# A change to a kernel

A Trainium2 kernel in raw Bass. Each change is traced through the code before it is run; then its result is given, and at the end why.

## The inputs

From the reference program:

~~~python
kernel_name = 'mk_decoder_preln_d1_seqx_r4_e64f81'
~~~

The reference program's inputs, by name, type and shape:

~~~text
x: float32 [8, 256, 512]
ctx_2048: float32 [8, 256, 512]
L0_attn_Wq: float32 [512, 512]
L0_attn_Wk: float32 [512, 128]
L0_attn_Wv: float32 [512, 128]
L0_attn_Wo: float32 [512, 512]
L0_xattn_ssm_kernel: float32 [32, 512]
L0_xattn_D: float32 [32]
L0_ffn_w_gate: float32 [2048, 512]
L0_ffn_w_up: float32 [2048, 512]
L0_ffn_w_down: float32 [512, 2048]
L0_ffn_subln_weight: float32 [2048]
~~~

## The kernel

This version passes the check below. Parts that the changes do not touch are left out, as marked.

~~~python
from contextlib import ExitStack
import concourse.bass as bass
from concourse import mybir
ALU = mybir.AluOpType
ACT = mybir.ActivationFunctionType
AX = mybir.AxisListType
BF16 = mybir.dt.bfloat16
F32 = mybir.dt.float32
I32 = mybir.dt.int32
P = 128
B, T, C = 8, 256, 512
TT = T // P
CK = C // P
HKV, G, DH = 4, 4, 32
HQ = HKV * G
NV = TT * HKV
H2, HD = 32, 8
L = C
LB = L // P
PAIRS = HD * (HD + 1) // 2
KROW = 640
FF = 2048
NT = B * TT
WCH = 12
LN_EPS, RMS_EPS, SUB_EPS, Q_EPS = 1e-5, 1.1920929e-07, 1e-6, 1e-5
RSQRT_GUESS = float(0x5F3759DF)
MAGIC = 12582912.0
def pair_at(i):
    return i * HD - i * (i - 1) // 2
class Signal:
    def __init__(self, sem, per):
        self.sem, self.per = sem, per
    def at(self, turn, n):
        return turn * self.per + n
def wait(eng, signal, turn, n):
    eng.wait_ge(signal.sem, signal.at(turn, n))
def apart(eng):
    eng.nop(nofuse=True)
def spread(ap, n):
    return ap[:, :, None].broadcast_to([ap.shape[0], ap.shape[1], n])
def attention(nc, ctx, m, x, wq, wv, wo, ssm, dskip, wall, krows):
    def sb(name, shape, dt=F32):
        return ctx.enter_context(nc.sbuf_tensor(name, shape, dt))
    def sig(name, per=1):
        return Signal(ctx.enter_context(nc.semaphore(name)), per)
# ... lines 46 to 50 left out
    xn, xt = sb("xn", [P, TT, C]), sb("xt", [P, CK, T])
# ... lines 52 to 64 left out
    S, TB, MB = m.ps[:, 0:4, :], m.ps[:, 4:6, :], m.ps[:, 6:8, :]
# ... lines 66 to 82 left out
    def _(sp):
        xv = x.rearrange("b (t p) c -> p (b t) c", p=P)
        sp.dma_start(m.x[:, 0:TT, :], xv[:, 0:TT, :]).then_inc(d_x0.sem, 16)
        sp.dma_start(wq_s[:], wq.rearrange("(k p) n -> p k n", p=P)).then_inc(d_w.sem, 16)
        sp.dma_start(wv_s[:], wv.rearrange("(k p) n -> p k n", p=P)).then_inc(d_w.sem, 16)
        sp.dma_start(m.x[:, TT:, :], xv[:, TT:, :]).then_inc(d_x.sem, 16)
        sp.dma_start(kp[:, P - 1:P - 1 + L], ssm).then_inc(d_k.sem, 16)
        sp.dma_start(dk[:], dskip.rearrange("(h o) -> h o", o=1)).then_inc(d_k.sem, 16)
        sp.dma_start(wo_s[:], wo.rearrange("(k p) n -> p k n", p=P)).then_inc(d_w.sem, 16)
        sp.wait_ge(c_kp.sem, 1)
        sp.wait_ge(c_pad.sem, 2)
        sp.dma_start(krows[:, :], kp[:]).then_inc(d_kp.sem, 16)
        for r in range(2):
            sp.dma_start(wst[:, r, :], wall[r]).then_inc(d_ws[r].sem, 16)
        with sp.Fori(2, 7) as i:
            for r in range(2):
                wait(sp, s_abs, i - 2, r + 1)
                sp.dma_start(wst[:, r, :], wall[bass.ds((i - 1) * 2 + r, 1)].rearrange("o p n -> (o p) n")
                             ).then_inc(d_ws[r].sem, 16)
        sp.wait_ge(d_kp.sem, 16)
    @block.tensor
    def _(pe):
        def a_front(i, first):
            for t in range(TT):
                wait(pe, s_xn, i, t + 1)
                if not first:
                    if isinstance(i, int) and i == 1:
                        wait(pe, s_qte, 0, 2)
                    else:
                        wait(pe, s_q2e, i - 2, t + 1)
                for k in range(CK):
                    mm = pe.transpose(TB[:, t, k * P:(k + 1) * P], xn[:, t, k * P:(k + 1) * P], m.ident[:])
                mm.then_inc(s_xt.sem, 1)
        def a_qv(i, first):
            wait(pe, s_xte, i, 2)
            if first:
                pe.wait_ge(d_w.sem, 48)
            for t in range(TT):
                for k in range(CK):
                    mm = pe.matmul(TB[:, 0, t * P:(t + 1) * P], xt[:, k, t * P:(t + 1) * P], wv_s[:, k, :],
                                   start=(k == 0), stop=(k == CK - 1))
            mm.then_inc(s_v.sem, 1)
            for t in range(TT):
                for k in range(CK):
                    mm = pe.matmul(MB[:, t, :], xt[:, k, t * P:(t + 1) * P], wq_s[:, k, :],
                                   start=(k == 0), stop=(k == CK - 1))
                mm.then_inc(s_q.sem, 1)
        def a_back(i):
            for t in range(TT):
                wait(pe, s_qn, i, t + 1)
                if t == 0:
                    wait(pe, s_vn, i, 1)
                for k in range(CK):
                    mm = pe.transpose(TB[:, t, k * P:(k + 1) * P], qn[:, t, k * P:(k + 1) * P], m.ident[:])
                mm.then_inc(s_qt.sem, 1)
            for t in range(TT):
                mm = pe.transpose(MB[:, 0, t * P:(t + 1) * P], vn[:, t, :], m.ident[:])
            mm.then_inc(s_ktp.sem, 1)
        def scores(i):
            wait(pe, s_qte, i, 2)
            wait(pe, s_kte, i, 1)
            for n in range(16):
                s, gp, kv = n // 8, n // 4 % 2, n % 4
                if n >= 2:
                    wait(pe, s_e, i, n - 1)
                pe.matmul(S[:, n % 2, :], kt[:, kv, s * P:(s + 1) * P], qt[:, 2 * gp:2 * gp + 2, :],
                          start=True, stop=True).then_inc(s_sc.sem, 1)
        def q2_transpose(i, has_next=True):
            for t in range(TT):
                wait(pe, s_xn2, i, t + 1)
                if has_next:
                    wait(pe, s_qte, i + 1, t + 1)
                else:
                    wait(pe, s_q2e, i - 1, t + 1)
                for k in range(CK):
                    mm = pe.transpose(TB[:, t, k * P:(k + 1) * P], xn2[:, t, k * P:(k + 1) * P], m.ident[:])
                mm.then_inc(s_q2t.sem, 1)
        def pv(i):
            wait(pe, s_e, i, 16)
            wait(pe, s_vo, i, 1)
            for first, sig_ in ((0, s_den), (2, s_pv)):
                for gp in range(2):
                    for s in range(TT):
                        for kv in range(HKV):
                            mm = pe.matmul(S[kv * DH:(kv + 1) * DH, first + gp, :],
                                           vo[:, s, kv * DH:(kv + 1) * DH] if first else m.ones[:, 0:DH],
                                           pt[:, s, kv, gp * C:(gp + 1) * C],
                                           start=(s == 0), stop=(s == TT - 1))
                    mm.then_inc(sig_.sem, 1)
        def project(i):
            for t in range(TT):
                wait(pe, s_y, i, 2)
                for k in range(CK):
                    mm = pe.matmul(S[:, 2 + t, :], yt[:, k, t * P:(t + 1) * P], wo_s[:, k, :],
                                   start=(k == 0), stop=(k == CK - 1))
                mm.then_inc(s_wo.sem, 1)
        def turn(i, has_prev=True, has_next=True):
            scores(i)
            if has_prev:
                q2_transpose(i - 1)
            if has_next:
                a_front(i + 1, False)
            pv(i)
            if has_next:
                a_qv(i + 1, False)
            project(i)
            if has_next:
                a_back(i + 1)
# ... lines 191 to 194 left out
        turn(0, has_prev=False)
# ... lines 196 to 200 left out
    def _(act):
        def a_front(i):
            for t in range(TT):
                wait(act, s_xt, i, t + 1)
                act.copy(xt[:, :, t * P:(t + 1) * P], TB[:, t, :].rearrange("p (k t) -> p k t", k=CK)
                         ).then_inc(s_xte.sem, 1)
            wait(act, s_v, i, 1)
            act.activation(sq[:, 0:TT * P], TB[:, 0, 0:TT * P], ACT.Square).then_inc(s_sq.sem, 1)
            act.copy(vn.rearrange("p t n -> p (t n)"), TB[:, 0, 0:TT * P]).then_inc(s_vn.sem, 1)
            for t in range(TT):
                wait(act, s_q, i, t + 1)
                act.activation(sq[:, TT * P + t * C:TT * P + (t + 1) * C], MB[:, t, :], ACT.Square
                               ).then_inc(s_sq.sem, 1)
        def a_back(i):
            wait(act, s_ktp, i, 1)
            for kv in range(HKV):
                r = slice(kv * DH, (kv + 1) * DH)
                last = act.copy(kt[r, kv, :], MB[r, 0, 0:T])
            last.then_inc(s_kte.sem, 1)
        def exponentials(i):
            for n in range(16):
                s, gp, kv = n // 8, n // 4 % 2, n % 4
                wait(act, s_sc, i, n + 1)
                c = s * HKV + kv
                act.activation(pt[:, s, kv, gp * C:(gp + 1) * C], S[:, n % 2, :],
                               ACT.Exp, scale=rqk[:, c:c + 1]).then_inc(s_e.sem, 1)
        def q2_out(i):
            for t in range(TT):
                wait(act, s_q2t, i, t + 1)
                act.copy(m.qo.rearrange("p l b n -> p l (b n)")[:, :, bass.ds(i * T + t * P, P)],
                         TB[:, t, :].rearrange("p (k t) -> p k t", k=CK)).then_inc(s_q2e.sem, 1)
        def project(i, has_prev):
            for t in range(TT):
                wait(act, s_wo, i, t + 1)
                if t == 0 and has_prev:
                    wait(act, s_sso, i - 1, 2)
                elif t == 1:
                    wait(act, s_sso, i, 1)
                act.activation(osq[:], S[:, 2 + t, :], ACT.Square, accum_out=sso[:, t:t + 1]
                               ).then_inc(s_sso.sem, 1)
        def weight_sums(i):
            for r in range(2):
                act.wait_ge(d_ws[r].sem, i * 16)
                act.activation(wst[:, r, :], wst[:, r, :], ACT.Abs,
                               accum_out=m.wabs[:, bass.ds((i - 1) * 2 + r, 1)]).then_inc(s_abs.sem, 1)
        def turn(i, has_prev=True, has_next=True, middle=False):
            exponentials(i)
            if has_prev:
                q2_out(i - 1)
            if has_next:
                a_front(i + 1)
            project(i, has_prev)
            if has_next:
                a_back(i + 1)
            if middle:
                weight_sums(i)
# ... lines 257 to 259 left out
        turn(0, has_prev=False)
# ... lines 261 to 265 left out
    def _(dve):
        def row(i, t):
            return m.x[:, bass.ds(i * TT + t, 1), :].rearrange("p o c -> p (o c)")
        def layer_norm_stats(i, stats, mv, ve, bn, agg, var):
            apart(dve)
            for t in range(TT):
                nc.vector.bn_stats(stats[:, t, :], row(i, t)).then_inc(bn.sem, 1)
            for t in range(TT):
                wait(dve, bn, i, t + 1)
                apart(dve)
                nc.vector.bn_aggr(mv[:, t, :], stats[:, t, :]).then_inc(agg.sem, 1)
            wait(dve, agg, i, 2)
            nc.vector.tensor_scalar(ve[:], mv[:, :, 1], LN_EPS, None, ALU.add).then_inc(var.sem, 1)
        def a_front(i):
            layer_norm_stats(i, stats, mv, ve1, s_bn1, s_mv1, s_ve1)
            wait(dve, s_rs1, i, 1)
            for t in range(TT):
                nc.vector.tensor_scalar(xn[:, t, :], row(i, t), mv[:, t, 0:1], rs1[:, t:t + 1],
                                        ALU.subtract, ALU.mult).then_inc(s_xn.sem, 1)
        def a_mid(i, first=False):
            for part, (lo, hi) in enumerate(((0, NV + HQ), (NV + HQ, NV + 2 * HQ))):
                v, n, r = ve2[:, lo:hi], nt[:, lo:hi], rqk[:, lo:hi]
                wait(dve, s_sq, i, part + 2)
                nc.vector.tensor_reduce(ssq[:, lo:hi], sq[:, lo * DH:hi * DH].rearrange("p (n d) -> p n d", d=DH),
                                        AX.X, ALU.add).then_inc(s_ssq.sem, 1)
                wait(dve, s_ssq, i, part + 1)
                nc.vector.tensor_scalar(v, ssq[:, lo:hi], 1.0 / DH, RMS_EPS, ALU.mult, ALU.add
# ... lines 293 to 302 left out
                for k in range(3):
# ... lines 304 to 307 left out
                    wait(dve, s_nr, i, at + 3 * k + 4)
                    nc.vector.scalar_tensor_tensor(r, n, 1.5, r, ALU.add, ALU.mult).then_inc(s_nr.sem, 1)
                wait(dve, s_nr, i, at + 11)
                nc.vector.tensor_tensor(qn[:, part, :].rearrange("p (h d) -> p h d", d=DH),
# ... lines 312 to 314 left out
        def a_back(i):
            for t in range(TT):
                wait(dve, s_qt, i, t + 1)
                nc.vector.tensor_copy(qt[:, :, t * P:(t + 1) * P], TB[:, t, :].rearrange("p (k t) -> p k t", k=CK)
                                      ).then_inc(s_qte.sem, 1)
        def head_norm(i, first):
            for gp in range(2):
                wait(dve, s_den, i, gp + 1)
                if gp == 0 and not first:
                    wait(dve, s_y, i - 1, 2)
                nc.vector.reciprocal(rden[:, gp * C:(gp + 1) * C], S[:, gp, :]).then_inc(s_rd.sem, 1)
            for gp in range(2):
                wait(dve, s_pv, i, gp + 1)
                wait(dve, s_rd, i, gp + 1)
                nc.vector.tensor_tensor(yt[:, 2 * gp:2 * gp + 2, :].rearrange("p g t -> p (g t)"), S[:, 2 + gp, :],
                                        rden[:, gp * C:(gp + 1) * C], ALU.mult).then_inc(s_y.sem, 1)
        def residual(i):
            wait(dve, s_sso, i, 2)
            nc.vector.tensor_scalar(ve3[:], sso[:], 1.0 / C, RMS_EPS, ALU.mult, ALU.add).then_inc(s_ve3.sem, 1)
            wait(dve, s_ro, i, 1)
            for t in range(TT):
                nc.vector.scalar_tensor_tensor(row(i, t), S[:, 2 + t, :], ro[:, t:t + 1], row(i, t),
                                               ALU.mult, ALU.add).then_inc(s_x1.sem, 1)
            wait(dve, s_x1, i, 2)
            layer_norm_stats(i, stats2, mv2, ve4, s_bn2, s_mv2, s_ve4)
            wait(dve, s_rs4, i, 1)
            for t in range(TT):
                nc.vector.tensor_scalar(xn2[:, t, :], row(i, t), mv2[:, t, 0:1], rs4[:, t:t + 1],
                                        ALU.subtract, ALU.mult).then_inc(s_xn2.sem, 1)
        def turn(i, has_next=True, first=False):
            if has_next:
                a_front(i + 1)
            head_norm(i, first)
            if has_next:
                a_mid(i + 1)
                a_back(i + 1)
            residual(i)
        nc.vector.memset(half[:], -0.5).then_inc(c_half.sem, 1)
        nc.vector.memset(m.ones[:], 1.0).then_inc(c_ones.sem, 1)
        nc.vector.memset(kt[:], 0.0).then_inc(c_kt.sem, 1)
        nc.vector.memset(m.magic[:, 0:1], MAGIC).then_inc(c_ones.sem, 1)
        nc.vector.memset(m.magic[:, 1:2], -MAGIC).then_inc(c_ones.sem, 1)
        nc.vector.memset(kp[:, 0:P - 1], 0.0).then_inc(c_pad.sem, 1)
        nc.vector.memset(kp[:, P - 1 + L:KROW], 0.0).then_inc(c_pad.sem, 1)
        dve.wait_ge(d_x0.sem, 16)
        a_front(0)
        dve.wait_ge(d_k.sem, 32)
        nc.vector.tensor_tensor(kp[:, P - 1:P], kp[:, P - 1:P], dk[:], ALU.add).then_inc(c_kp.sem, 1)
        a_mid(0, first=True)
        a_back(0)
        dve.wait_ge(d_x.sem, 16)
        turn(0, first=True)
# ... lines 367 to 370 left out
    def _(pool):
        def power(out, var, signal_in, signal_out, i):
            wait(pool, signal_in, i, 1)
            nc.gpsimd.tensor_tensor(out[:], var[:], half[:, 0:var.shape[1]], ALU.pow).then_inc(signal_out.sem, 1)
        def a(i, first=False):
            power(rs1, ve1, s_ve1, s_rs1, i)
            wait(pool, s_vn, i, 1)
            if not first:
                wait(pool, s_pv, i - 1, 2)
            apart(pool)
            nc.gpsimd.tensor_copy(vo[:], vn[:]).then_inc(s_vo.sem, 1)
        def b(i):
            power(ro, ve3, s_ve3, s_ro, i)
            power(rs4, ve4, s_ve4, s_rs4, i)
        nc.gpsimd.memset(m.ident[:], 0.0).then_inc(c_ident.sem, 1)
        pool.wait_ge(c_ident.sem, 1)
        nc.gpsimd.affine_select(out=m.ident[:], in_=m.ident[:], compare_op=ALU.not_equal, fill=1.0, base=0,
                                pattern=[[-1, P]], channel_multiplier=1).then_inc(c_ident.sem, 1)
        pool.wait_ge(c_half.sem, 1)
        a(0, first=True)
        a(1)
        b(0)
        with pool.Fori(1, B - 1) as i:
            a(i + 1)
            b(i)
        b(B - 1)
def convolve(nc, ctx, m, ctxt, wall, krows):
    def sb(name, shape, dt=F32):
        return ctx.enter_context(nc.sbuf_tensor(name, shape, dt))
    def sig(name, per=1):
        return Signal(ctx.enter_context(nc.semaphore(name)), per)
    NB = LB * B
# ... lines 403 to 414 left out
    PR = H2 // 2
    block = ctx.enter_context(nc.Block())
    @block.sync
    def _(sp):
        sp.dma_start(m.big.rearrange("p (l n) -> p l n", l=LB), ctxt.rearrange("l p b n -> p l (b n)")
                     ).then_inc(d_c.sem, 16)
        def load_toeplitz(h, r):
            src = bass.AP(krows.tensor, h * KROW, [[1, P], [1, L]])
            sp.dma_start(toep[r][:], src).then_inc(d_t[r].sem, 16)
        def load_weights(n, r):
            sp.dma_start(m.wst[:, r, :], wall[bass.ds(n, 1)].rearrange("o p n -> (o p) n")
                         ).then_inc(d_wc[r].sem, 16)
        for r in range(2):
            load_toeplitz(r, r)
            load_weights(r, r)
        with sp.Fori(1, PR) as i:
            for r in range(2):
                sp.wait_ge(s_conv.sem, 2 * i + r - 1)
                load_toeplitz(2 * i + r, r)
    @block.gpsimd
    def _(pool):
        def products(h, r):
            for i in range(HD):
                n = HD - i
                out = kv[r].rearrange("p l (b s) -> p (l b) s", s=PAIRS)[:, :, pair_at(i):pair_at(i) + n]
                last = nc.gpsimd.tensor_tensor(out, c[:, :, bass.ds(h * HD + i, n)],
                                               c[:, :, bass.ds(h * HD + i, 1)].broadcast_to([P, NB, n]), ALU.mult)
            last.then_inc(s_kv.sem, 1)
        pool.wait_ge(d_c.sem, 16)
        for r in range(2):
            products(r, r)
        with pool.Fori(1, PR) as i:
            for r in range(2):
                pool.wait_ge(s_conv.sem, 2 * i + r - 1)
                products(2 * i + r, r)
    @block.tensor
    def _(pe):
        pe.wait_ge(c_sum.sem, 1)
        pe.matmul(m.ps[:, 0, 0:3], m.ones[:], wsum[:], start=True, stop=True).then_inc(c_tot.sem, 1)
        def conv(h, r, first):
            pe.wait_ge(d_t[r].sem, (h // 2 + 1) * 16 if first else (h + 1) * 16)
            pe.wait_ge(s_kv.sem, (h + 1) if first else 2 * h + r + 1)
            for lb in range(LB):
                for d in range(lb + 1):
                    mm = pe.matmul(m.ps[:, 4 * r + lb, 0:B * PAIRS], toep[r][:, d * P:(d + 1) * P],
                                   kv[r][:, lb - d, :], start=(d == 0), stop=(d == lb))
            mm.then_inc(s_conv.sem, 1)
        pe.wait_ge(c_mean.sem, 1)
        conv(0, 0, True)
        conv(1, 1, True)
        with pe.Fori(1, PR) as i:
            for r in range(2):
                pe.wait_ge(s_ys.sem, 2 * i + r - 1)
                conv(i, r, False)
    @block.scalar
    def _(act):
        def empty(r, conv_count):
            act.wait_ge(s_conv.sem, conv_count)
            act.copy(ys[r][:], m.ps[:, 4 * r:4 * r + 4, 0:B * PAIRS]).then_inc(s_ys.sem, 1)
        def round_chunk(n, r):
            act.activation(m.wst[:, r, :], m.wst[:, r, :], ACT.Identity, bias=m.magic[:, 0:1],
                           scale=m.wscale[:, bass.ds(n, 1)]).then_inc(s_rnd.sem, 1)
        def sign_chunk(n, r):
            act.activation(m.wt[:, bass.ds(n, 1), :].rearrange("p o n -> p (o n)"), m.wst[:, r, :], ACT.Sign,
                           bias=m.magic[:, 1:2]).then_inc(s_tern.sem, 1)
        act.wait_ge(c_scale.sem, 2)
        for r in range(2):
            act.wait_ge(d_wc[r].sem, 16)
            empty(r, r + 1)
            round_chunk(r, r)
            act.wait_ge(s_rnd.sem, r + 1)
            sign_chunk(r, r)
        with act.Fori(1, 6) as i:
            for r in range(2):
                act.wait_ge(s_tern.sem, 2 * i + r - 1)
                act.dma_start(m.wst[:, r, :], wall[bass.ds(2 * i + r, 1)].rearrange("o p n -> (o p) n")
                              ).then_inc(d_wc[r].sem, 16)
            for r in range(2):
                act.wait_ge(s_red.sem, 2 * i + r - 1)
                empty(r, 2 * i + r + 1)
                act.wait_ge(d_wc[r].sem, (i + 1) * 16)
                round_chunk(2 * i + r, r)
                act.wait_ge(s_rnd.sem, 2 * i + r + 1)
                sign_chunk(2 * i + r, r)
        with act.Fori(6, PR) as i:
            for r in range(2):
                act.wait_ge(s_red.sem, 2 * i + r - 1)
                empty(r, 2 * i + r + 1)
    @block.vector
    def _(dve):
        nc.vector.tensor_reduce(wsum[:], m.wabs.rearrange("p (w k) -> p w k", w=3), AX.X, ALU.add
                                ).then_inc(c_sum.sem, 1)
        dve.wait_ge(c_tot.sem, 1)
        nc.vector.tensor_scalar(m.wmean[:], m.ps[:, 0, 0:3], 1.0 / (FF * C), Q_EPS, ALU.mult, ALU.max
                                ).then_inc(c_mean.sem, 1)
        dve.wait_ge(c_mean.sem, 1)
        nc.vector.reciprocal(wsum[:], m.wmean[:]).then_inc(c_scale.sem, 1)
        dve.wait_ge(c_scale.sem, 1)
        nc.vector.tensor_copy(m.wscale.rearrange("p (w k) -> p w k", w=3), spread(wsum[:], 4)
                              ).then_inc(c_scale.sem, 1)
        def contract(h, r, count, first):
            q = qo[:, :, bass.ds(h * HD, HD)]
            y = ys[r].rearrange("p l (b s) -> p (l b) s", s=PAIRS)
            dve.wait_ge(s_ys.sem, count)
            for i in range(HD):
                n, at = HD - i, pair_at(i)
                last = nc.vector.tensor_tensor(z[r][:, :, i:HD, i], y[:, :, at:at + n],
                                        qo[:, :, bass.ds(h * HD + i, 1)].broadcast_to([P, NB, n]), ALU.mult)
                if i < HD - 1:
                    last = nc.vector.tensor_tensor(z[r][:, :, i, i + 1:HD], y[:, :, at + 1:at + n],
                                            qo[:, :, bass.ds(h * HD + i + 1, n - 1)], ALU.mult)
            last.then_inc(s_z.sem, 1)
            dve.wait_ge(s_z.sem, count)
            apart(dve)
            nc.vector.tensor_reduce(q, z[r][:], AX.X, ALU.add).then_inc(s_red.sem, 1)
        contract(0, 0, 1, True)
        contract(1, 1, 2, True)
        with dve.Fori(1, PR) as i:
            for r in range(2):
                dve.wait_ge(s_red.sem, 2 * i + r - 1)
                contract(2 * i + r, r, 2 * i + r + 1, False)
def ffn(nc, ctx, m, g, out):
    def sb(name, shape, dt=F32):
        return ctx.enter_context(nc.sbuf_tensor(name, shape, dt))
    def two(name, shape, dt=F32):
        return [sb(f"{name}{r}", shape, dt) for r in range(2)]
    def sig(name, per=1):
        return Signal(ctx.enter_context(nc.semaphore("f_" + name)), per)
    IC = FF // C
    FK = FF // P
    gate_w, up_w = m.wt[:, 0:4, :], m.wt[:, 4:8, :]
    down_w = m.wt[:, 8:12, :].rearrange("p a (b n) -> p (a b) n", n=C)
    qo = m.qo.rearrange("p l b n -> p l (b n)")
    gb = sb("gb", [P, FF])
    identb = sb("identb", [P, P], BF16)
    half, w3 = sb("fhalf", [P, 1]), sb("w3", [P, 1])
    conv_part = sb("conv_part", [P, LB, P])
    st, mv, ve, rs = sb("st", [P, 6]), sb("mv3", [P, 2]), sb("ve", [P, 1]), sb("rs", [P, 1])
    xn, xq32, xq = sb("xn3", [P, C]), sb("xq32", [P, C]), sb("xq", [P, C], BF16)
    mx, cl, rc, s127, cx, cx2 = (sb(n, [P, 1]) for n in ("mx", "cl", "rc", "s127", "cx", "cx2"))
    cf = two("cf", [P, 1])
    xqt = sb("xqt", [P, CK, P], BF16)
    rl, r2, a = two("rl", [P, C]), two("r2", [P, C]), two("a", [P, C])
    asq, ss = sb("asq", [P, C]), sb("ss", [P, IC])
    act_w = [m.big[:, 0:FF], m.big[:, FF:2 * FF]]
    act32 = m.big[:, 2 * FF:3 * FF]
    act8, act8t = two("act8", [P, FF], BF16), sb("act8t", [P, FK, P], BF16)
    cc, sm, var, r4, cr, mb, bm, rb, rbc, qs = (sb(n, [P, 1]) for n in (
        "cc", "sm", "var", "r4", "cr", "mb", "bm", "rb", "rbc", "qs"))
    fd = two("fd", [P, 1])
    ot = two("ot", [P, C])
    GB, UB, TB, NB, DB = m.ps[:, 0:2, :], m.ps[:, 2:4, :], m.ps[:, 4, :], m.ps[:, 5:7, :], m.ps[:, 7, :]
    tbb = TB.bitcast(BF16)
    nbb = NB.rearrange("p a b -> p (a b)").bitcast(BF16)
    d_g, c_ident, c_half, c_w3 = (sig(n) for n in ("g_in", "ident", "half", "w3"))
    s_place, s_turned, s_x2, s_bn, s_mv, s_ve, s_rs, s_xn = (sig(n) for n in (
        "place", "turned", "x2", "bn", "mv", "ve", "rs", "xn"))
    s_mx, s_cl, s_rc, s_s127, s_cx, s_cx2, s_cf = (sig(n) for n in ("mx", "cl", "rc", "s127", "cx", "cx2", "cf"))
    s_x32, s_xq, s_xqt, s_xqe = (sig(n) for n in ("x32", "xq", "xqt", "xqe"))
    s_g, s_u, s_rl, s_r2, s_a, s_as, s_w = (sig(n, IC) for n in ("g", "u", "rl", "r2", "a", "as", "w"))
    s_sm, s_cc, s_var, s_r4, s_mb, s_cr, s_bm, s_rb, s_rbc, s_qs, s_fd = (sig(n) for n in (
        "sm", "cc", "var", "r4", "mb", "cr", "bm", "rb", "rbc", "qs", "fd"))
    s_a32, s_a8, s_a8t, s_dn, s_fin, s_a8e = (sig(n) for n in ("a32", "a8", "a8t", "dn", "fin", "a8e"))
    s_a8e.per = 2
    d_o = [sig("d_o0"), sig("d_o1")]
    block = ctx.enter_context(nc.Block())
    outv = out.rearrange("b (t p) c -> (b t) p c", p=P)
    def schedule(turn, fori):
        turn(0, 0, after=False, last=False)
        turn(1, 1, last=False)
        turn(2, 0, stored=False)
        turn(3, 1, stored=False)
        with fori(2, NT // 2 - 1) as i:
            for r in range(2):
                turn(2 * i + r, r, pair=i)
        turn(NT - 2, 0, pair=NT // 2 - 1)
        turn(NT - 1, 1, pair=NT // 2 - 1, rows=False)
    @block.sync
    def _(sp):
        sp.dma_start(gb[:], g.rearrange("(o n) -> o n", o=1).broadcast_to([P, FF])).then_inc(d_g.sem, 16)
        with sp.Fori(0, NT // 2) as i:
            for r in range(2):
                wait(sp, s_fin, 2 * i + r, 1)
                sp.dma_start(outv[bass.ds(2 * i + r, 1)].rearrange("o p c -> (o p) c"), ot[r][:]
                             ).then_inc(d_o[r].sem, 16)
        for r in range(2):
            sp.wait_ge(d_o[r].sem, 16 * NT // 2)
    @block.tensor
    def _(pe):
        def turn_conv_part(t, first=False):
            wait(pe, s_place, t, 1)
            if not first:
                wait(pe, s_xqe, t - 1, 1)
            for k in range(LB):
                mm = pe.transpose(TB[:, k * P:(k + 1) * P], conv_part[:, k, :], m.ident[:])
            mm.then_inc(s_turned.sem, 1)
        def turn_rows(t):
            wait(pe, s_xq, t, 1)
            for k in range(CK):
                mm = pe.transpose(tbb[:, k * P:(k + 1) * P], xq[:, k * P:(k + 1) * P], identb[:])
            mm.then_inc(s_xqt.sem, 1)
        def turn_act(t, r, first=False):
            wait(pe, s_a8, t, 1)
            if not first:
                wait(pe, s_a8e, t - 1, 2)
            for k in range(FK):
                mm = pe.transpose(nbb[:, k * P:(k + 1) * P], act8[r][:, k * P:(k + 1) * P], identb[:])
            mm.then_inc(s_a8t.sem, 1)
        def down(t, first=False):
            if not first:
                wait(pe, s_fin, t - 1, 1)
            for k in range(FK):
                if k % (FK // 2) == 0:
                    wait(pe, s_a8e, t, k // (FK // 2) + 1)
                mm = pe.matmul(DB, act8t[:, k, :], down_w[:, k, :], start=(k == 0), stop=(k == FK - 1))
            mm.then_inc(s_dn.sem, 1)
        def turn(t, r, after=True, last=True, rows=True, stored=True, pair=None):
            wait(pe, s_xqe, t, 1)
            for n in range(IC):
                if n >= 2:
                    wait(pe, s_a, t, n - 1)
                elif after:
                    wait(pe, s_a, t - 1, n + 3)
                for bank, wt, s in ((GB, gate_w, s_g), (UB, up_w, s_u)):
                    for k in range(CK):
                        mm = pe.matmul(bank[:, n % 2, :], xqt[:, k, :], wt[:, k, n * C:(n + 1) * C],
                                       start=(k == 0), stop=(k == CK - 1))
                    mm.then_inc(s.sem, 1)
                if n == 0 and rows:
                    turn_conv_part(t + 1)
            if last:
                turn_act(t - 2, r, first=not stored and r == 0)
            if rows:
                turn_rows(t + 1)
            if last:
                down(t - 2, first=not stored and r == 0)
        pe.wait_ge(c_ident.sem, 2)
        turn_conv_part(0, first=True)
        turn_rows(0)
        schedule(turn, pe.Fori)
        for t in (NT - 2, NT - 1):
            turn_act(t, t % 2)
            down(t)
    @block.scalar
    def _(act):
        def relu(t, n):
            wait(act, s_g, t, n + 1)
            act.activation(rl[n % 2][:], GB[:, n % 2, :], ACT.Relu).then_inc(s_rl.sem, 1)
            wait(act, s_rl, t, n + 1)
            act.activation(r2[n % 2][:], rl[n % 2][:], ACT.Square).then_inc(s_r2.sem, 1)
        def square(t, n, after=True):
            wait(act, s_a, t, n + 1)
            if n >= 1:
                wait(act, s_as, t, n)
            elif after:
                wait(act, s_as, t - 1, IC)
                wait(act, s_sm, t - 1, 1)
            act.activation(asq[:], a[n % 2][:], ACT.Square, accum_out=ss[:, n:n + 1]).then_inc(s_as.sem, 1)
        def rows_out(t):
            wait(act, s_xqt, t, 1)
            act.copy(xqt.rearrange("p k t -> p (k t)"), tbb[:, 0:C]).then_inc(s_xqe.sem, 1)
        def quantise(t, r):
            wait(act, s_qs, t, 1)
            act.activation(act32, act_w[r], ACT.Identity, bias=m.magic[:, 0:1], scale=qs[:]).then_inc(s_a32.sem, 1)
        def turn(t, r, after=True, last=True, rows=True, stored=True, pair=None):
            relu(t, 0)
            relu(t, 1)
            square(t, 0, after)
            relu(t, 2)
            square(t, 1)
            if after:
                quantise(t - 1, 1 - r)
            relu(t, 3)
            square(t, 2)
            square(t, 3)
            if rows:
                rows_out(t + 1)
        rows_out(0)
        schedule(turn, act.Fori)
        quantise(NT - 1, 1)
    @block.vector
    def _(dve):
        def row(t):
            return m.x[:, bass.ds(t, 1), :].rearrange("p o c -> p (o c)")
        def rows_a(t):
            wait(dve, s_turned, t, 1)
            nc.vector.tensor_tensor(row(t), TB, row(t), ALU.add).then_inc(s_x2.sem, 1)
            wait(dve, s_x2, t, 1)
            apart(dve)
            nc.vector.bn_stats(st[:], row(t)).then_inc(s_bn.sem, 1)
            wait(dve, s_bn, t, 1)
            apart(dve)
            nc.vector.bn_aggr(mv[:], st[:]).then_inc(s_mv.sem, 1)
            wait(dve, s_mv, t, 1)
            nc.vector.tensor_scalar(ve[:], mv[:, 1:2], LN_EPS, None, ALU.add).then_inc(s_ve.sem, 1)
        def rows_b(t):
            wait(dve, s_rs, t, 1)
            nc.vector.tensor_scalar(xn[:], row(t), mv[:, 0:1], rs[:], ALU.subtract, ALU.mult).then_inc(s_xn.sem, 1)
            wait(dve, s_xn, t, 1)
            nc.vector.tensor_reduce(mx[:], xn[:], AX.X, ALU.max, apply_absolute_value=True).then_inc(s_mx.sem, 1)
            wait(dve, s_mx, t, 1)
            nc.vector.tensor_scalar(cl[:], mx[:], Q_EPS, None, ALU.max).then_inc(s_cl.sem, 1)
            wait(dve, s_cl, t, 1)
            nc.vector.reciprocal(rc[:], cl[:]).then_inc(s_rc.sem, 1)
            nc.vector.tensor_scalar(cx[:], cl[:], 1.0 / 127.0, None, ALU.mult).then_inc(s_cx.sem, 1)
            wait(dve, s_rc, t, 1)
            nc.vector.tensor_scalar(s127[:], rc[:], 127.0, None, ALU.mult).then_inc(s_s127.sem, 1)
            wait(dve, s_cx, t, 1)
            nc.vector.tensor_scalar(cx2[:], cx[:], cx[:], w3[:], ALU.mult, ALU.mult).then_inc(s_cx2.sem, 1)
        def rows_c(t, r):
            wait(dve, s_s127, t, 1)
            nc.vector.tensor_scalar(xq32[:], xn[:], s127[:], MAGIC, ALU.mult, ALU.add).then_inc(s_x32.sem, 1)
            wait(dve, s_cx2, t, 1)
            nc.vector.tensor_scalar(cf[r][:], cx2[:], cx[:], None, ALU.mult).then_inc(s_cf.sem, 1)
            wait(dve, s_x32, t, 1)
            nc.vector.tensor_scalar(xq[:], xq32[:], -MAGIC, None, ALU.add).then_inc(s_xq.sem, 1)
        def chunk(t, n, after=True):
            wait(dve, s_r2, t, n + 1)
            wait(dve, s_u, t, n + 1)
            if n >= 2 or after:
                tp, np_ = (t, n - 1) if n >= 2 else (t - 1, n - 1 + IC)
                wait(dve, s_as, tp, np_)
                wait(dve, s_w, tp, np_)
            nc.vector.tensor_tensor(a[n % 2][:], UB[:, n % 2, :], r2[n % 2][:], ALU.mult).then_inc(s_a.sem, 1)
        def scale_a(t, r):
            wait(dve, s_as, t, IC)
            nc.vector.tensor_reduce(sm[:], ss[:], AX.X, ALU.add).then_inc(s_sm.sem, 1)
            nc.vector.tensor_scalar(cc[:], cf[r][:], cf[r][:], 1.0 / FF, ALU.mult, ALU.mult).then_inc(s_cc.sem, 1)
            wait(dve, s_cc, t, 1)
            wait(dve, s_sm, t, 1)
            nc.vector.tensor_scalar(var[:], sm[:], cc[:], SUB_EPS, ALU.mult, ALU.add).then_inc(s_var.sem, 1)
            wait(dve, s_w, t, IC)
            nc.vector.tensor_reduce(mb[:], act_w[r], AX.X, ALU.max, apply_absolute_value=True).then_inc(s_mb.sem, 1)
        def scale_b(t, r):
            wait(dve, s_r4, t, 1)
            nc.vector.tensor_scalar(cr[:], r4[:], cf[r][:], None, ALU.mult).then_inc(s_cr.sem, 1)
            wait(dve, s_mb, t, 1)
            wait(dve, s_cr, t, 1)
            nc.vector.tensor_scalar(bm[:], mb[:], cr[:], Q_EPS, ALU.mult, ALU.max).then_inc(s_bm.sem, 1)
            wait(dve, s_bm, t, 1)
            nc.vector.reciprocal(rb[:], bm[:]).then_inc(s_rb.sem, 1)
            wait(dve, s_rb, t, 1)
            nc.vector.tensor_scalar(qs[:], rb[:], cr[:], 127.0, ALU.mult, ALU.mult).then_inc(s_qs.sem, 1)
            nc.vector.tensor_scalar(fd[r][:], bm[:], m.wmean[:, 2:3], 1.0 / 127.0, ALU.mult, ALU.mult
                                    ).then_inc(s_fd.sem, 1)
        def act_out(t):
            wait(dve, s_a8t, t, 1)
            for h in range(2):
                nc.vector.tensor_copy(act8t[:, 8 * h:8 * h + 8, :].rearrange("p k t -> p (k t)"),
                                      nbb[:, 1024 * h:1024 * h + 1024]).then_inc(s_a8e.sem, 1)
        def final(t, r, stores):
            wait(dve, s_dn, t, 1)
            wait(dve, s_fd, t, 1)
            if stores is not None:
                dve.wait_ge(d_o[r].sem, stores * 16)
            nc.vector.scalar_tensor_tensor(ot[r][:], DB, fd[r][:], row(t), ALU.mult, ALU.add).then_inc(s_fin.sem, 1)
        def turn(t, r, after=True, last=True, rows=True, stored=True, pair=None):
            chunk(t, 0, after)
            if after:
                scale_a(t - 1, 1 - r)
            chunk(t, 1, after)
            if after:
                scale_b(t - 1, 1 - r)
            if rows:
                rows_a(t + 1)
            chunk(t, 2)
            if rows:
                rows_b(t + 1)
                rows_c(t + 1, 1 - r)
            chunk(t, 3)
            if last:
                act_out(t - 2)
                final(t - 2, r, pair - 1 if stored else None)
        nc.vector.memset(half[:], -0.5).then_inc(c_half.sem, 1)
        nc.vector.tensor_scalar(w3[:], m.wmean[:, 0:1], m.wmean[:, 0:1], m.wmean[:, 1:2], ALU.mult, ALU.mult
                                ).then_inc(c_w3.sem, 1)
        dve.wait_ge(c_w3.sem, 1)
        rows_a(0)
        rows_b(0)
        rows_c(0, 0)
        schedule(turn, dve.Fori)
        scale_a(NT - 1, 1)
        scale_b(NT - 1, 1)
        for t in (NT - 2, NT - 1):
            act_out(t)
            final(t, t % 2, NT // 2 - 1)
    @block.gpsimd
    def _(pool):
        def place(t, first=False):
            if not first:
                wait(pool, s_turned, t - 1, 1)
            apart(pool)
            nc.gpsimd.tensor_copy(conv_part[:], qo[:, :, bass.ds(t * P, P)]).then_inc(s_place.sem, 1)
        def power(out, var, ready, done, t):
            wait(pool, ready, t, 1)
            nc.gpsimd.tensor_tensor(out[:], var[:], half[:], ALU.pow).then_inc(done.sem, 1)
        def weigh(t, n, r):
            wait(pool, s_a, t, n + 1)
            nc.gpsimd.tensor_tensor(act_w[r][:, n * C:(n + 1) * C], a[n % 2][:], gb[:, n * C:(n + 1) * C], ALU.mult
                                    ).then_inc(s_w.sem, 1)
        def integers(t, r):
            wait(pool, s_a32, t, 1)
            apart(pool)
            nc.gpsimd.tensor_scalar(act8[r][:], act32, 1.0, -MAGIC, ALU.mult, ALU.add).then_inc(s_a8.sem, 1)
        def turn(t, r, after=True, last=True, rows=True, stored=True, pair=None):
            place_next = not (isinstance(t, int) and t == NT - 2)
            weigh(t, 0, r)
            if after:
                power(r4, var, s_var, s_r4, t - 1)
            weigh(t, 1, r)
            if rows:
                power(rs, ve, s_ve, s_rs, t + 1)
            weigh(t, 2, r)
            if after:
                integers(t - 1, 1 - r)
            if rows and place_next:
                place(t + 2)
            weigh(t, 3, r)
        nc.gpsimd.memset(identb[:], 0.0).then_inc(c_ident.sem, 1)
        pool.wait_ge(c_ident.sem, 1)
        nc.gpsimd.affine_select(out=identb[:], in_=identb[:], compare_op=ALU.not_equal, fill=1.0, base=0,
                                pattern=[[-1, P]], channel_multiplier=1).then_inc(c_ident.sem, 1)
        pool.wait_ge(c_half.sem, 1)
        pool.wait_ge(d_g.sem, 16)
        place(0, first=True)
        power(rs, ve, s_ve, s_rs, 0)
        place(1)
        schedule(turn, pool.Fori)
        power(r4, var, s_var, s_r4, NT - 1)
        integers(NT - 1, 1)
class Memory:
    pass
def decoder_layer(nc, x, ctxt, wq, wv, wo, ssm, dskip, wall, g, out):
    krows = nc.dram_tensor("krows", (H2, KROW), F32, kind="Internal").ap()
    with ExitStack() as ctx:
        def sb(name, shape, dt=F32):
            return ctx.enter_context(nc.sbuf_tensor(name, shape, dt))
        m = Memory()
        m.x = sb("x_all", [P, NT, C])
        m.qo = sb("qo", [P, LB, B, T])
        m.big = sb("big", [P, 8192])[:]
# ... lines 856 to 858 left out
        m.ps = ctx.enter_context(nc.psum_tensor("ps", [P, 8, 512], F32))
        with ExitStack() as outer:
            m.wst = outer.enter_context(nc.sbuf_tensor("wst", [P, 2, FF], F32))
            with ExitStack() as stage:
                attention(nc, stage, m, x, wq, wv, wo, ssm, dskip, wall, krows)
        m.wt = sb("wt", [P, WCH, FF], BF16)
        with ExitStack() as stage:
            m.wst = stage.enter_context(nc.sbuf_tensor("wst2", [P, 2, FF], F32))
            convolve(nc, stage, m, ctxt, wall, krows)
        with ExitStack() as stage:
            ffn(nc, stage, m, g, out)
def kernel(**inputs):
    import numpy as np
    import concourse.bacc as bacc
    from concourse.bass_utils import run_bass_kernel_spmd
    f = {k: np.ascontiguousarray(v) for k, v in inputs.items()}
# ... lines 875 to 877 left out
    wall = np.concatenate([
        f["L0_ffn_w_gate"].T.reshape(4, P, FF), f["L0_ffn_w_up"].T.reshape(4, P, FF),
        f["L0_ffn_w_down"].T.reshape(4, 4, P, C).transpose(0, 2, 1, 3).reshape(4, P, FF)])
    arrays = {"x": f["x"], "ctxt": ctxt, "wq": wq, "wv": f["L0_attn_Wv"], "wo": wo,
              "ssm": f["L0_xattn_ssm_kernel"], "dskip": f["L0_xattn_D"], "wall": wall,
              "g": f["L0_ffn_subln_weight"]}
    arrays = {k: np.ascontiguousarray(v) for k, v in arrays.items()}
    nc = bacc.Bacc("TRN2", target_bir_lowering=False, num_devices=1)
    aps = [nc.dram_tensor(f"in_{k}", v.shape, mybir.dt.from_np(v.dtype), kind="ExternalInput").ap()
           for k, v in arrays.items()]
    out = nc.dram_tensor("out_y", (B, T, C), F32, kind="ExternalOutput").ap()
# ... lines 889 to 892 left out
~~~

## The check

Each version is built for the chip and then run in the instruction-level simulator with its race detector on. The run must end, and the outputs must be finite and agree with the reference within bounds. A version can fail by a data race, a semaphore race, a deadlock, NaN or inf, wrong values, a read of memory that it has not written, or a refusal by the build. The simulator fills memory that was never written with NaN and refuses most reads of bytes that still belong to an earlier tile.

## Change 1, to the kernel above

~~~diff
--- before.py
+++ after.py
@@ -550,17 +550,18 @@
     half, w3 = sb("fhalf", [P, 1]), sb("w3", [P, 1])
     conv_part = sb("conv_part", [P, LB, P])
     st, mv, ve, rs = sb("st", [P, 6]), sb("mv3", [P, 2]), sb("ve", [P, 1]), sb("rs", [P, 1])
-    xn, xq32, xq = sb("xn3", [P, C]), sb("xq32", [P, C]), sb("xq", [P, C], BF16)
+    xn, xq32, xq = sb("xn3", [P, C]), sb("xq32", [P, C]), two("xq", [P, C], BF16)
     mx, cl, rc, s127, cx, cx2 = (sb(n, [P, 1]) for n in ("mx", "cl", "rc", "s127", "cx", "cx2"))
-    cf = two("cf", [P, 1])
-    xqt = sb("xqt", [P, CK, P], BF16)
+    cf_all = sb("cf_all", [P, NT])
+    xqt = two("xqt", [P, CK, P], BF16)
     rl, r2, a = two("rl", [P, C]), two("r2", [P, C]), two("a", [P, C])
     asq, ss = sb("asq", [P, C]), sb("ss", [P, IC])
     act_w = [m.big[:, 0:FF], m.big[:, FF:2 * FF]]
     act32 = m.big[:, 2 * FF:3 * FF]
     act8, act8t = two("act8", [P, FF], BF16), sb("act8t", [P, FK, P], BF16)
-    cc, sm, var, r4, cr, mb, bm, rb, rbc, qs = (sb(n, [P, 1]) for n in (
-        "cc", "sm", "var", "r4", "cr", "mb", "bm", "rb", "rbc", "qs"))
+    mb4 = sb("mb4", [P, IC])
+    cc, sm, var, r4, cr, mb, bm, rb, qs = (sb(n, [P, 1]) for n in (
+        "cc", "sm", "var", "r4", "cr", "mb", "bm", "rb", "qs"))
     fd = two("fd", [P, 1])
     ot = two("ot", [P, C])
     GB, UB, TB, NB, DB = m.ps[:, 0:2, :], m.ps[:, 2:4, :], m.ps[:, 4, :], m.ps[:, 5:7, :], m.ps[:, 7, :]
@@ -571,9 +572,9 @@
         "place", "turned", "x2", "bn", "mv", "ve", "rs", "xn"))
     s_mx, s_cl, s_rc, s_s127, s_cx, s_cx2, s_cf = (sig(n) for n in ("mx", "cl", "rc", "s127", "cx", "cx2", "cf"))
     s_x32, s_xq, s_xqt, s_xqe = (sig(n) for n in ("x32", "xq", "xqt", "xqe"))
-    s_g, s_u, s_rl, s_r2, s_a, s_as, s_w = (sig(n, IC) for n in ("g", "u", "rl", "r2", "a", "as", "w"))
-    s_sm, s_cc, s_var, s_r4, s_mb, s_cr, s_bm, s_rb, s_rbc, s_qs, s_fd = (sig(n) for n in (
-        "sm", "cc", "var", "r4", "mb", "cr", "bm", "rb", "rbc", "qs", "fd"))
+    s_g, s_u, s_rl, s_r2, s_a, s_as, s_w, s_mb4 = (sig(n, IC) for n in ("g", "u", "rl", "r2", "a", "as", "w", "mb4"))
+    s_sm, s_cc, s_var, s_r4, s_mb, s_cr, s_bm, s_rb, s_qs, s_fd = (sig(n) for n in (
+        "sm", "cc", "var", "r4", "mb", "cr", "bm", "rb", "qs", "fd"))
     s_a32, s_a8, s_a8t, s_dn, s_fin, s_a8e = (sig(n) for n in ("a32", "a8", "a8t", "dn", "fin", "a8e"))
     s_a8e.per = 2
     d_o = [sig("d_o0"), sig("d_o1")]
@@ -587,8 +588,8 @@
         with fori(2, NT // 2 - 1) as i:
             for r in range(2):
                 turn(2 * i + r, r, pair=i)
-        turn(NT - 2, 0, pair=NT // 2 - 1)
-        turn(NT - 1, 1, pair=NT // 2 - 1, rows=False)
+        turn(NT - 2, 0, pair=NT // 2 - 1, rows=False)
+        turn(NT - 1, 1, pair=NT // 2 - 1, rows=False, more=False)
     @block.sync
     def _(sp):
         sp.dma_start(gb[:], g.rearrange("(o n) -> o n", o=1).broadcast_to([P, FF])).then_inc(d_g.sem, 16)
@@ -604,14 +605,16 @@
         def turn_conv_part(t, first=False):
             wait(pe, s_place, t, 1)
             if not first:
-                wait(pe, s_xqe, t - 1, 1)
+                wait(pe, s_x2, t - 1, 1)
             for k in range(LB):
                 mm = pe.transpose(TB[:, k * P:(k + 1) * P], conv_part[:, k, :], m.ident[:])
             mm.then_inc(s_turned.sem, 1)
-        def turn_rows(t):
+        def turn_rows(t, r, behind=True):
             wait(pe, s_xq, t, 1)
+            if behind:
+                wait(pe, s_x2, t + 1, 1)
             for k in range(CK):
-                mm = pe.transpose(tbb[:, k * P:(k + 1) * P], xq[:, k * P:(k + 1) * P], identb[:])
+                mm = pe.transpose(tbb[:, k * P:(k + 1) * P], xq[r][:, k * P:(k + 1) * P], identb[:])
             mm.then_inc(s_xqt.sem, 1)
         def turn_act(t, r, first=False):
             wait(pe, s_a8, t, 1)
@@ -628,7 +631,7 @@
                     wait(pe, s_a8e, t, k // (FK // 2) + 1)
                 mm = pe.matmul(DB, act8t[:, k, :], down_w[:, k, :], start=(k == 0), stop=(k == FK - 1))
             mm.then_inc(s_dn.sem, 1)
-        def turn(t, r, after=True, last=True, rows=True, stored=True, pair=None):
+        def turn(t, r, after=True, last=True, rows=True, more=True, stored=True, pair=None):
             wait(pe, s_xqe, t, 1)
             for n in range(IC):
                 if n >= 2:
@@ -637,20 +640,22 @@
                     wait(pe, s_a, t - 1, n + 3)
                 for bank, wt, s in ((GB, gate_w, s_g), (UB, up_w, s_u)):
                     for k in range(CK):
-                        mm = pe.matmul(bank[:, n % 2, :], xqt[:, k, :], wt[:, k, n * C:(n + 1) * C],
+                        mm = pe.matmul(bank[:, n % 2, :], xqt[r][:, k, :], wt[:, k, n * C:(n + 1) * C],
                                        start=(k == 0), stop=(k == CK - 1))
                     mm.then_inc(s.sem, 1)
                 if n == 0 and rows:
-                    turn_conv_part(t + 1)
-            if last:
-                turn_act(t - 2, r, first=not stored and r == 0)
-            if rows:
-                turn_rows(t + 1)
+                    turn_conv_part(t + 2)
+                if n == 2 and more:
+                    turn_rows(t + 1, 1 - r, behind=rows)
+                if n == 2 and last:
+                    turn_act(t - 2, r, first=not stored and r == 0)
             if last:
                 down(t - 2, first=not stored and r == 0)
         pe.wait_ge(c_ident.sem, 2)
         turn_conv_part(0, first=True)
-        turn_rows(0)
+        turn_rows(0, 0, behind=False)
+        wait(pe, s_xqe, 0, 1)
+        turn_conv_part(1)
         schedule(turn, pe.Fori)
         for t in (NT - 2, NT - 1):
             turn_act(t, t % 2)
@@ -670,13 +675,13 @@
                 wait(act, s_as, t - 1, IC)
                 wait(act, s_sm, t - 1, 1)
             act.activation(asq[:], a[n % 2][:], ACT.Square, accum_out=ss[:, n:n + 1]).then_inc(s_as.sem, 1)
-        def rows_out(t):
+        def rows_out(t, r):
             wait(act, s_xqt, t, 1)
-            act.copy(xqt.rearrange("p k t -> p (k t)"), tbb[:, 0:C]).then_inc(s_xqe.sem, 1)
+            act.copy(xqt[r].rearrange("p k t -> p (k t)"), tbb[:, 0:C]).then_inc(s_xqe.sem, 1)
         def quantise(t, r):
             wait(act, s_qs, t, 1)
             act.activation(act32, act_w[r], ACT.Identity, bias=m.magic[:, 0:1], scale=qs[:]).then_inc(s_a32.sem, 1)
-        def turn(t, r, after=True, last=True, rows=True, stored=True, pair=None):
+        def turn(t, r, after=True, last=True, rows=True, more=True, stored=True, pair=None):
             relu(t, 0)
             relu(t, 1)
             square(t, 0, after)
@@ -684,12 +689,12 @@
             square(t, 1)
             if after:
                 quantise(t - 1, 1 - r)
+            if more:
+                rows_out(t + 1, 1 - r)
             relu(t, 3)
             square(t, 2)
             square(t, 3)
-            if rows:
-                rows_out(t + 1)
-        rows_out(0)
+        rows_out(0, 0)
         schedule(turn, act.Fori)
         quantise(NT - 1, 1)
     @block.vector
@@ -725,9 +730,9 @@
             wait(dve, s_s127, t, 1)
             nc.vector.tensor_scalar(xq32[:], xn[:], s127[:], MAGIC, ALU.mult, ALU.add).then_inc(s_x32.sem, 1)
             wait(dve, s_cx2, t, 1)
-            nc.vector.tensor_scalar(cf[r][:], cx2[:], cx[:], None, ALU.mult).then_inc(s_cf.sem, 1)
+            nc.vector.tensor_scalar(cf_all[:, bass.ds(t, 1)], cx2[:], cx[:], None, ALU.mult).then_inc(s_cf.sem, 1)
             wait(dve, s_x32, t, 1)
-            nc.vector.tensor_scalar(xq[:], xq32[:], -MAGIC, None, ALU.add).then_inc(s_xq.sem, 1)
+            nc.vector.tensor_scalar(xq[r][:], xq32[:], -MAGIC, None, ALU.add).then_inc(s_xq.sem, 1)
         def chunk(t, n, after=True):
             wait(dve, s_r2, t, n + 1)
             wait(dve, s_u, t, n + 1)
@@ -736,18 +741,24 @@
                 wait(dve, s_as, tp, np_)
                 wait(dve, s_w, tp, np_)
             nc.vector.tensor_tensor(a[n % 2][:], UB[:, n % 2, :], r2[n % 2][:], ALU.mult).then_inc(s_a.sem, 1)
-        def scale_a(t, r):
+        def greatest(t, n, r):
+            wait(dve, s_w, t, n + 1)
+            nc.vector.tensor_reduce(mb4[:, n:n + 1], act_w[r][:, n * C:(n + 1) * C], AX.X, ALU.max,
+                                    apply_absolute_value=True).then_inc(s_mb4.sem, 1)
+        def scale(t, r):
+            cf = cf_all[:, bass.ds(t, 1)]
             wait(dve, s_as, t, IC)
             nc.vector.tensor_reduce(sm[:], ss[:], AX.X, ALU.add).then_inc(s_sm.sem, 1)
-            nc.vector.tensor_scalar(cc[:], cf[r][:], cf[r][:], 1.0 / FF, ALU.mult, ALU.mult).then_inc(s_cc.sem, 1)
+            nc.vector.tensor_scalar(cc[:], cf, cf, 1.0 / FF, ALU.mult, ALU.mult).then_inc(s_cc.sem, 1)
             wait(dve, s_cc, t, 1)
             wait(dve, s_sm, t, 1)
             nc.vector.tensor_scalar(var[:], sm[:], cc[:], SUB_EPS, ALU.mult, ALU.add).then_inc(s_var.sem, 1)
-            wait(dve, s_w, t, IC)
-            nc.vector.tensor_reduce(mb[:], act_w[r], AX.X, ALU.max, apply_absolute_value=True).then_inc(s_mb.sem, 1)
+            wait(dve, s_mb4, t, IC)
+            nc.vector.tensor_reduce(mb[:], mb4[:], AX.X, ALU.max).then_inc(s_mb.sem, 1)
         def scale_b(t, r):
+            cf = cf_all[:, bass.ds(t, 1)]
             wait(dve, s_r4, t, 1)
-            nc.vector.tensor_scalar(cr[:], r4[:], cf[r][:], None, ALU.mult).then_inc(s_cr.sem, 1)
+            nc.vector.tensor_scalar(cr[:], r4[:], cf, None, ALU.mult).then_inc(s_cr.sem, 1)
             wait(dve, s_mb, t, 1)
             wait(dve, s_cr, t, 1)
             nc.vector.tensor_scalar(bm[:], mb[:], cr[:], Q_EPS, ALU.mult, ALU.max).then_inc(s_bm.sem, 1)
@@ -768,22 +779,28 @@
             if stores is not None:
                 dve.wait_ge(d_o[r].sem, stores * 16)
             nc.vector.scalar_tensor_tensor(ot[r][:], DB, fd[r][:], row(t), ALU.mult, ALU.add).then_inc(s_fin.sem, 1)
-        def turn(t, r, after=True, last=True, rows=True, stored=True, pair=None):
+        def turn(t, r, after=True, last=True, rows=True, more=True, stored=True, pair=None):
             chunk(t, 0, after)
             if after:
-                scale_a(t - 1, 1 - r)
+                greatest(t - 1, 3, 1 - r)
+                scale(t - 1, 1 - r)
             chunk(t, 1, after)
             if after:
                 scale_b(t - 1, 1 - r)
+            greatest(t, 0, r)
             if rows:
-                rows_a(t + 1)
+                rows_a(t + 2)
             chunk(t, 2)
+            greatest(t, 1, r)
             if rows:
-                rows_b(t + 1)
-                rows_c(t + 1, 1 - r)
-            chunk(t, 3)
+                rows_b(t + 2)
             if last:
                 act_out(t - 2)
+            chunk(t, 3)
+            greatest(t, 2, r)
+            if rows:
+                rows_c(t + 2, r)
+            if last:
                 final(t - 2, r, pair - 1 if stored else None)
         nc.vector.memset(half[:], -0.5).then_inc(c_half.sem, 1)
         nc.vector.tensor_scalar(w3[:], m.wmean[:, 0:1], m.wmean[:, 0:1], m.wmean[:, 1:2], ALU.mult, ALU.mult
@@ -792,8 +809,12 @@
         rows_a(0)
         rows_b(0)
         rows_c(0, 0)
+        rows_a(1)
+        rows_b(1)
+        rows_c(1, 1)
         schedule(turn, dve.Fori)
-        scale_a(NT - 1, 1)
+        greatest(NT - 1, 3, 1)
+        scale(NT - 1, 1)
         scale_b(NT - 1, 1)
         for t in (NT - 2, NT - 1):
             act_out(t)
@@ -816,19 +837,18 @@
             wait(pool, s_a32, t, 1)
             apart(pool)
             nc.gpsimd.tensor_scalar(act8[r][:], act32, 1.0, -MAGIC, ALU.mult, ALU.add).then_inc(s_a8.sem, 1)
-        def turn(t, r, after=True, last=True, rows=True, stored=True, pair=None):
-            place_next = not (isinstance(t, int) and t == NT - 2)
+        def turn(t, r, after=True, last=True, rows=True, more=True, stored=True, pair=None):
+            if rows:
+                place(t + 2)
             weigh(t, 0, r)
             if after:
                 power(r4, var, s_var, s_r4, t - 1)
             weigh(t, 1, r)
             if rows:
-                power(rs, ve, s_ve, s_rs, t + 1)
+                power(rs, ve, s_ve, s_rs, t + 2)
             weigh(t, 2, r)
             if after:
                 integers(t - 1, 1 - r)
-            if rows and place_next:
-                place(t + 2)
             weigh(t, 3, r)
         nc.gpsimd.memset(identb[:], 0.0).then_inc(c_ident.sem, 1)
         pool.wait_ge(c_ident.sem, 1)
@@ -839,6 +859,7 @@
         place(0, first=True)
         power(rs, ve, s_ve, s_rs, 0)
         place(1)
+        power(rs, ve, s_ve, s_rs, 1)
         schedule(turn, pool.Fori)
         power(r4, var, s_var, s_r4, NT - 1)
         integers(NT - 1, 1)
~~~

### Trace

1. Diff hunks in order.
- Buffers: `xq` and `xqt` are doubled, `cf` becomes `cf_all` [P,16], `mb4` [P,4] is added, `rbc` goes.
- Semaphores: `s_mb4` (per 4) is added, `s_rbc` goes.
- `schedule`: turn 14 has `rows=False`, turn 15 also `more=False`.
- PE: the convolution transpose runs for t+2. `turn_rows(t+1)` and `turn_act(t-2)` move behind chunk 2 (banks 4, 5, 6). The prologue adds `turn_conv_part(1)`.
- ACT: `rows_out(t+1)` moves before `relu(t,3)`.
- DVE: rows work is for t+2, the maximum is taken in four pieces, and `act_out` moves before chunk 3. The prologue prepares rows 0 and 1.
- Pool: `place(t+2)` moves to the head of the turn, `power(rs)` is for t+2, and `power(rs, ..., 1)` joins the prologue.

2. Do the counts cover 16 rows? The prologue makes rows 0 and 1. Turns 0 to 3, Fori i=2..6 (t=4..13), 14 and 15 follow. Turns with rows are 0..13, making rows 2..15. `turn_rows(t+1)` runs in turns 0..14, giving 1..15. `place` runs 0, 1, then 2..15. Each count closes at 16.

3. Prologue, can it stall? PE turns row 0 after `s_place` 1, DVE `rows_a(0)` gives `s_x2`=1, Pool gives `s_rs`=1, and `rows_c(0,0)` gives `s_xq`=1. PE transposes, ACT gives `s_xqe`=1. PE then needs `s_place` 2. Pool `place(1)` needs only `s_turned` 1, already given. DVE `rows_a(1)` gets `s_turned` 2, and the added Pool `power` serves `rows_b(1)`. No cycle.

4. Bank 4 (TB) has one user at a time? In turn t, PE first waits `s_xqe` t+1 (row t copied out), and `turn_conv_part(t+2)` waits `s_x2` for t+1, so the earlier DVE read is over. `turn_rows(t+1)` waits `wait(pe, s_x2, t + 1, 1)` with its own t equal to t+1, meaning row t+2 was read. At turn 14 `behind=False`. The last DVE read was `rows_a(15)` in turn 13, and `s_xq` for 15 was incremented after it; ACT's copy of row 14 closed at turn 14's opening wait. For t=0: values 1, 2, then 3. No overlap remains.

5. Turn t as a wait chain, middle trip t=4. PE chunk 0 needs `s_a` of turn 3 chunk 3; `turn_conv_part(6)` needs `place(6)`, which needs `s_turned` for 5, from turn 3. PE chunk 1 follows. DVE chunk 0 leads to `greatest(3,3)`, needing `weigh(3,3)`, which Pool does in turn 3 after `integers(2)`, fed by ACT turn 3. `scale(3)` gives `s_sm`, releasing `square(4,0)`. Chunk 1, then `scale_b(3)` with Pool `r4` after `weigh(4,0)`, then `greatest(4,0)`, then `rows_a(6)`. All sources precede.

6. Could `act_out(2)` before chunk 3 block? It needs `s_a8t` from PE after chunk 2 and after `turn_rows(5)`. That needs `s_xq` for 5 (DVE turn 3) and `s_x2` for 6 (just done by `rows_a`). PE chunk 2 needs only `s_a` 17. `s_a8` for 2 came in Pool turn 3. `rows_b(6)` needs `s_rs`, issued after `weigh(4,1)`. The queue moves on.

7. ACT order: `quantise(3)` needs `s_qs` from `scale_b(3)`, before `rows_a`; `rows_out(5)` needs PE `turn_rows(5)`; only then `relu(4,3)`. Chunk 3 on DVE waits for that relu, and everything ACT waits on stands earlier in the DVE queue than chunk 3. At t=0 `quantise` is absent, and `rows_out(1)` needs `s_x2` 3, from `rows_a(2)`. Closed.

8. `xqt[1-r]`: `rows_out(t+1)` overwrites what turn t-1's matmuls read. It waits `s_xqt` for t+1, from a PE transpose after those matmuls; the Trainium skill's TensorE page has matmuls start and complete in program order. The current turn reads `xqt[r]`. No race.

9. `xq[r]`: `rows_c(t+2,r)` rewrites the buffer of row t. `turn_rows(t)` finished before `s_xqe` for t, which gates turn t's matmuls and so the `s_u` that DVE chunk 0 waits on. For row 2, the reader is `turn_rows(0)`, also behind. Ordered.

10. `mb4`: `greatest(t,0..2)` raises `s_mb4` to 4t+3, `greatest(t,3)` in turn t+1 to 4t+4, and `scale` waits for exactly 4t+4. Column 0 is rewritten after `scale_b(t-1)` waited on `s_mb`, so the read has completed. All four columns are written before the first read. Absolute values make the second maximum equal to the old one.

11. `act_w[r]`: `weigh(t,0,r)` overwrites what `quantise(t-2)` read; Pool already waited `s_a32` for t-2. The DVE reads of t-2 precede the `s_a` that Pool waits on. `quantise(t-1)` follows `s_qs`, `s_mb`, `s_mb4`, `s_w`. Closed.

12. `act8`, `act8t`, banks 5 to 7: `integers(t-1)` follows `s_a` of turn t, itself behind PE turn t-1 including its `turn_act(t-3)`. `act_out(t-2)` waits `s_a8t`, behind `down(t-3)` on PE. `turn_act` waits `s_a8e` of the former row (except turn 2), `down` waits `s_fin`. The tail handles 14 and 15 with the same waits.

13. `conv_part`, `rs`, `ve`, `mv`: `place(t+2)` waits `s_turned` for t+1. `power(rs)` for t+2 waits `s_ve`, incremented after `rows_b(t+1)` had waited on `s_xn`, so `rs` and `mv` are free. `ve` is free once `s_rs` was waited. Closed.

14. `cf_all`: column t+2 is written in turn t and first read in turn t+3; columns 0 and 1 come from the prologue. `s_cf` has no waiter. Is the read ordered? After the write DVE issues `xq` with `s_xq`, which PE waits on before the matmuls whose `s_u` returns to DVE; the Trainium skill calls VectorE strict FIFO. The `cx`/`cx2` rewrite in the next `rows_b` lies behind waits on later DVE completions such as `s_ve` through Pool's `s_rs`.

15. Is the operand legal? `cf` is now a [P,1] fp32 scalar at a runtime offset, used twice in `cc`. The skill permits [P,1] scalars of one dtype. ACT already takes `m.wscale[:, bass.ds(n, 1)]` so, but no printed DVE line uses a runtime scalar; whether the builder takes it is not settled here.

16. Space and names: growth is 1024+1024+56+16-4 = 2116 bytes per partition. Printed large tensors in the ffn stage sum to roughly 197,000 bytes against about 212,800 usable; hidden constants are small. Semaphore count is unchanged. No `rbc` use remains.

17. Forecast: no fault found. The riskiest access is the bank-4 reuse by `turn_rows`, closed by `wait(pe, s_x2, t + 1, 1)`. The residual risk is the runtime-offset scalar on DVE. A pass is expected.

Verdict before the run: it passes the check (chance of passing: 85 in 100).

### Result

The version passed the check.

## Why change 1 passed

A near version deadlocked:

~~~text
DeadlockException: Deadlock detected!
simulate(): machine quiescent with 50 timeline(s) still parked — deadlock:
  core 0 I-1955: parked on SemWait { wait: SyncWait { sync_type: semaphore, id: 190, ant_name: Some("f_xqe"), wait_mode: sem_ge_imm, wait_value: Some(2), wait_reg: None }, receive_overhead_ns: 29 }
  core 0 I-1973: parked on DeviceAcqu
~~~

From that version to this one:

~~~diff
--- before.py
+++ after.py
@@ -606,5 +606,5 @@
             wait(pe, s_place, t, 1)
             if not first:
-                wait(pe, s_xqe, t - 1, 1)
+                wait(pe, s_x2, t - 1, 1)
             for k in range(LB):
                 mm = pe.transpose(TB[:, k * P:(k + 1) * P], conv_part[:, k, :], m.ident[:])
@@ -655,4 +655,5 @@
         turn_conv_part(0, first=True)
         turn_rows(0, 0, behind=False)
+        wait(pe, s_xqe, 0, 1)
         turn_conv_part(1)
         schedule(turn, pe.Fori)
~~~

The easiest place to break is bank 4 (`TB`), now used in turn t first for the convolution transpose of row t+2 and only after chunk 2 for the `xq` transpose of row t+1. The near version opened `turn_conv_part` with `wait(pe, s_xqe, t - 1, 1)`. In turn 0 the call for row 2 therefore asked for `s_xqe` at 2, the row 1 copy. ACT makes that copy only after `turn_rows(1, ...)`, which stands later in the same PE queue. Only row 0 had been copied, so the count stayed at 1. The message shows exactly this wait: `f_xqe`, `wait_value: Some(2)`.

This version waits `wait(pe, s_x2, t - 1, 1)`, which `rows_a(1)` in the DVE prologue already meets with 2. It orders the transpose after the last DVE read of the bank. ACT's read of row t is covered by the turn's opening `wait(pe, s_xqe, t, 1)`. For row 1 in the prologue no turn has opened yet, so the added `wait(pe, s_xqe, 0, 1)` keeps the transpose behind ACT's copy; leaving it out was not run. Later, `wait(pe, s_x2, t + 1, 1)` in `turn_rows` holds back the other reuse.

The deciding rule comes from the code: a queue must not wait for a count whose producer depends on a later instruction of that queue.

On a chip. No chip run of this version is shown, and a pass in the simulator leaves that open.

The trace in hindsight. The forecast was right. Step 4 decided it: it followed both users of bank 4 and their waits, and step 3 cleared the prologue with `s_xqe` at 1. Step 5 is false in "PE chunk 0 needs `s_a` of turn 3 chunk 3": `wait(pe, s_a, t - 1, n + 3)` gives 15 at t=4, the increment of chunk 2, the former user of that bank half. The conclusion of that step stands. The byte growth of 2116 recounts correctly. Step 15 left open whether the builder takes the runtime-offset scalar on DVE; the pass settles that for the build and simulator. Step 16 estimated around left-out allocations, and the build settles that space was enough.

To carry over. When a software pipeline is deepened by a row and two uses of one PSUM bank swap order in a queue, recompute which use now precedes each write, and check that the awaited count is produced without any later instruction of the waiting queue. Check the prologue separately, where the turn's opening wait does not yet apply.
